# A change to a kernel

A Trainium2 kernel in Tile for eight cores. Each change is traced through the code before it is run; then its result is given, and at the end why.

## The inputs

From the reference program:

~~~python
kernel_name = 'mk_flamingo_gated_d1_seqx_r4_28e059'
~~~

The reference program's inputs, by name, type and shape, before any split over the cores:

~~~text
x: bfloat16 [16, 256, 512]
ctx_2048: bfloat16 [16, 256, 512]
g_xattn: bfloat16 [1]
g_ffn: bfloat16 [1]
L0_xattn_time_decay: bfloat16 [512]
L0_xattn_time_first: bfloat16 [512]
L0_ffn_router: bfloat16 [512, 8]
L0_ffn_w_up_gate: bfloat16 [8, 512, 704]
L0_ffn_w_down: bfloat16 [8, 352, 512]
L0_ffn_shared_w_up_gate: bfloat16 [512, 2816]
L0_ffn_shared_w_down: bfloat16 [1408, 512]
~~~

## The kernel

This version passes the check below.

~~~python
from concourse import bass, mybir
from concourse.masks import make_identity
from concourse.libnrt import TRN2_NUM_CORES_PER_NODE, PhysicalAddress, get_dma_mask_from_physical, logical_to_physical_core_id
AF = mybir.ActivationFunctionType
ALU = mybir.AluOpType
AX = mybir.AxisListType
F32 = mybir.dt.float32
BF = mybir.dt.bfloat16
U32 = mybir.dt.uint32
I32 = mybir.dt.int32
P = 128
D = 512
T = 256
E = 8
I = 352
J = 1408
CAP = 1280.0
SHIFT = 20.0
W = 130
NT = 15
NS = 12
NODE = TRN2_NUM_CORES_PER_NODE
def routes(node_id_4):
    phys = [logical_to_physical_core_id(lg, node_id_4, trn_type="TRN2") for lg in range(NODE)]
    return {phys[lg]: (lg % 8, phys[lg - lg % 8]) for lg in range(NODE)}
def input_shard_spec():
    c = ("core_a", "core_b", "hbm")
    return {"x": (c, None, None), "ctx_2048": (c, None, None)}
def kernel(tc, ins, outs):
    nc = tc.nc
    out = outs[0]
    pid = nc.partition_id()
    groups = [list(range(8))]
    with (
        tc.sbuf_pool(name="const", bufs=1) as cp,
        tc.sbuf_pool(name="wts", bufs=1) as wp,
        tc.sbuf_pool(name="wk", bufs=1) as sp,
        tc.sbuf_pool(name="wk2", bufs=2) as sp2,
        tc.sbuf_pool(name="wk4", bufs=3) as sp4,
        tc.psum_pool(name="ps", bufs=2) as pp,
    ):
        ep_cm = tc.sbuf_pool(name='early', bufs=1)
        ep = ep_cm.__enter__()
        x_sb = ep.tile([P, 4, D], BF, name="x_sb")
        v_sb = ep.tile([P, 4, D], BF, name="v_sb")
        td = cp.tile([P, 4], BF, name="td")
        tf = cp.tile([P, 4], BF, name="tf")
        gg = cp.tile([P, 2], BF, name="gg")
        rt = cp.tile([P, 4, E], BF, name="rt")
        for h in range(2):
            nc.sync.dma_start(out=x_sb[:, h, :], in_=ins["x"][0, h * P:(h + 1) * P, :])
        nc.sync.dma_start(out=td[:], in_=ins["L0_xattn_time_decay"][:].rearrange("(c p) -> p c", p=P))
        nc.sync.dma_start(out=tf[:], in_=ins["L0_xattn_time_first"][:].rearrange("(c p) -> p c", p=P))
        nc.sync.dma_start(out=x_sb[:, 2:4, :], in_=ins["x"][1].rearrange("(h p) d -> p h d", p=P))
        for b in range(2):
            nc.sync.dma_start(out=v_sb[:, 2 * b:2 * b + 2, :], in_=ins["ctx_2048"][b].rearrange("(h p) d -> p h d", p=P))
        nc.sync.dma_start(out=gg[:, 0:1], in_=ins["g_xattn"][:].unsqueeze(0).broadcast_to([P, 1]))
        nc.sync.dma_start(out=gg[:, 1:2], in_=ins["g_ffn"][:].unsqueeze(0).broadcast_to([P, 1]))
        nc.sync.dma_start(out=rt[:], in_=ins["L0_ffn_router"].rearrange("(c p) e -> p c e", p=P))
        wsu = wp.tile([P, 4, 2 * J], BF, name="wsu")
        for c in range(4):
            nc.sync.dma_start(out=wsu[:, c, :], in_=ins["L0_ffn_shared_w_up_gate"][c * P:(c + 1) * P, :])
        wsd = wp.tile([P, 11, D], BF, name="wsd")
        WU = 4 * 2 * I
        weu = wp.tile([P, E * WU], BF, name="weu")
        wed = wp.tile([P, E * 3 * D], BF, name="wed")
        xnd = nc.dram_tensor("xnd", [4 * P, D], BF)
        obuf = nc.dram_tensor("obuf", [NT * P, D], BF)
        loads = []
        for e in range(E):
            w3 = e * 3 * D
            for dst, src in ((weu[:, e * WU:(e + 1) * WU].rearrange("p (c m) -> p c m", c=4),
                              ins["L0_ffn_w_up_gate"][e].rearrange("(c p) m -> p c m", p=P)),
                             (wed[:, w3:w3 + 2 * D].rearrange("p (c d) -> p c d", c=2),
                              ins["L0_ffn_w_down"][e, 0:256, :].rearrange("(c p) d -> p c d", p=P)),
                             (wed[0:96, w3 + 2 * D:w3 + 3 * D], ins["L0_ffn_w_down"][e, 256:352, :])):
                loads.append(nc.sync.dma_start(out=dst, in_=src).ins)
        loads.append(nc.sync.dma_start(out=wsd[:], in_=ins["L0_ffn_shared_w_down"].rearrange("(c p) d -> p c d", p=P)).ins)
        nc.scalar.preload_act_table_set("natural_log_exp_and_others")
        nosync = mybir.DependencyInfo(mybir.DependencyClass.NoSync, mybir.DependencyReason.DATA)
        tp_cm = tc.sbuf_pool(name='tmp', bufs=2)
        tp = tp_cm.__enter__()
        zz = cp.tile([P, D], BF, name="zz")
        nc.vector.memset(zz[:], 0.0)
        idf = cp.tile([P, P], F32, name="idf")
        make_identity(nc, idf[:])
        idb = cp.tile([P, P], BF, name="idb")
        make_identity(nc, idb[:])
        epst = cp.tile([P, 1], F32, name="epst")
        nc.gpsimd.memset(epst[:], 1e-5)
        mh = cp.tile([P, 4], F32, name="mh")
        nc.gpsimd.memset(mh[:], -0.5)
        EEs = [tp.tile([P, 2, 2, 4, W], BF, name="EE") for b in range(2)]
        for EE in EEs:
            nc.gpsimd.memset(EE[:, :, :, :, 0:1], 0.0)
        ew = cp.tile([P, 4], F32, name="ew")
        nc.scalar.activation(ew[:], td[:], AF.Exp)
        nc.scalar.activation(ew[:], ew[:], AF.Exp, scale=-1.0)
        uab = cp.tile([P, 2, 4], F32, name="uab")
        nc.gpsimd.tensor_scalar(uab[:, 0, :], tf[:], -1.0, 0.0, op0=ALU.mult, op1=ALU.min)
        nc.gpsimd.tensor_scalar(uab[:, 1, :], tf[:], 0.0, None, op0=ALU.min)
        AB = cp.tile([P, 2, 4], F32, name="AB")
        ab_exp = nc.scalar.activation(AB[:], uab[:], AF.Exp)
        EW = ep.tile([P, 2, 4, W], F32, name="EW")
        for h in range(2):
            nc.gpsimd.tensor_copy(EW[:, h], ew[:].unsqueeze(2).broadcast_to([P, 4, W]))
            nc.gpsimd.memset(EW[:, h, :, 0:3 - h], 0.0)
        dg = ep.tile([P, 2, 4, P], BF, name="dg")
        for c in range(4):
            for j in range(2):
                nc.gpsimd.tensor_scalar(dg[:, j, c, :], idb[:], AB[:, j, c:c + 1], None, op0=ALU.mult)
        ltri = cp.tile([P, 8, 8], F32, name="ltri")
        nc.gpsimd.memset(ltri[:], 1.0)
        nc.gpsimd.affine_select(out=ltri[:], in_=ltri[:], pattern=[[1, 8], [-1, 8]], compare_op=ALU.is_gt,
                                fill=0.0, base=0, channel_multiplier=0)
        tri = cp.tile([P, P], BF, name="tri")
        nc.gpsimd.memset(tri[:], 1.0)
        nc.gpsimd.affine_select(out=tri[:], in_=tri[:], pattern=[[1, P]], compare_op=ALU.is_gt,
                                fill=0.0, base=0, channel_multiplier=-1)
        ones = cp.tile([P, P], BF, name="ones")
        nc.gpsimd.memset(ones[:], 1.0)
        iota8 = cp.tile([P, 8], F32, name="iota8")
        nc.gpsimd.iota(iota8[:], pattern=[[1, 8]], base=0, channel_multiplier=0, allow_small_or_imprecise_dtypes=True)
        iota16 = cp.tile([P, 16], F32, name="iota16")
        nc.gpsimd.iota(iota16[:], pattern=[[1, 16]], base=0, channel_multiplier=0, allow_small_or_imprecise_dtypes=True)
        iotap = cp.tile([P, 1], F32, name="iotap")
        nc.gpsimd.iota(iotap[:], pattern=[[0, 1]], base=0, channel_multiplier=1, allow_small_or_imprecise_dtypes=True)
        thr = cp.tile([P, 8, 4], F32, name="thr")
        nc.gpsimd.iota(thr[:], pattern=[[0, 8], [128, 4]], base=0, channel_multiplier=0, allow_small_or_imprecise_dtypes=True)
        ttc = cp.tile([P, 4, 2, 16], F32, name="ttc")
        nc.gpsimd.iota(ttc[:], pattern=[[1, 4], [0, 2], [0, 16]], base=0, channel_multiplier=0, allow_small_or_imprecise_dtypes=True)
        io1 = cp.tile([P, P], F32, name="io1")
        nc.gpsimd.iota(io1[:], pattern=[[1, P]], base=0, channel_multiplier=0, allow_small_or_imprecise_dtypes=True)
        iota128 = cp.tile([P, P], BF, name="iota128")
        nc.gpsimd.tensor_copy(iota128[:], io1[:])
        NX = 4
        Xb = [cp.tile([P, D], BF, name="Xb%d" % i) for i in range(NX)]
        for X in Xb:
            nc.gpsimd.memset(X[:], 0.0)
        x2 = sp.tile([P, 4, D], F32, name="x2")
        xnr = sp.tile([P, 4, D], BF, name="xnr")
        xnT = sp.tile([P, 4, 512], BF, name="xnT")
        lg = sp.tile([P, 4, E], F32, name="lg")
        hT = sp.tile([P, 11, 512], BF, name="hT")
        tg = cp.tile([P, 2], F32, name="tg")
        sync = mybir.DependencyInfo(mybir.DependencyClass.Sync, mybir.DependencyReason.DATA)
        def load_after(i, inst):
            tc.add_manual_dep(loads[i], inst.name, sync, reason="weights needed later")
        chain, pchain, achain = [], [], []
        def ordered(ch):
            def add(bi):
                if ch:
                    tc.add_manual_dep(bi.ins, ch[-1].name, nosync, reason="order of the WKV steps")
                ch.append(bi.ins)
                return bi
            return add
        dve, pool, act = ordered(chain), ordered(pchain), ordered(achain)
        achain.append(ab_exp.ins)
        last_exp = []
        warm = pp.tile([P, D], F32, name="warm", tag="pd")
        def keep_warm(n, after=None):
            for i in range(n):
                m = nc.tensor.matmul(warm[:], lhsT=zz[:, 0:P], rhs=zz[:], start=True, stop=True)
                if after is not None:
                    tc.add_manual_dep(m.ins, after.name, nosync, reason="between the WKV steps")
        mvs, rss, ks, vTs, vts, kTs, kms = [], [], [], [], [], {}, []
        for b in range(2):
            mvs.append(cp.tile([P, 2, 2], F32, name="mva%d" % b))
            rss.append(cp.tile([P, 2], F32, name="rsa%d" % b))
            ks.append(ks[0] if b else ep.tile([P, 2, D], F32, name="k_sb"))
            kms.append(cp.tile([P, 4], F32, name="km%d" % b))
            vTs.append(tp.tile([P, 4, T], BF, name="vs"))
        def ln_bn(b, h):
            st = sp2.tile([P, 6], F32, name="sta")
            dve(nc.vector.bn_stats(st[:], x_sb[:, 2 * b + h, :]))
            nc.vector.bn_aggr(mvs[b][:, h, :], st[:])
        def ln_rs(b):
            act(nc.scalar.activation(rss[b][:], mvs[b][:, :, 1], AF.Ln, bias=epst[:]))
            act(nc.scalar.activation(rss[b][:], rss[b][:], AF.Exp, scale=-0.5))
        def ln_k(b, h):
            dve(nc.vector.tensor_scalar(ks[b][:, h, :], x_sb[:, 2 * b + h, :], mvs[b][:, h, 0:1], rss[b][:, h:h + 1],
                                        op0=ALU.subtract, op1=ALU.mult))
        def ln_k_act(b, h):
            nm = sp2.tile([P, 1], F32, name="nma")
            dve(nc.vector.scalar_tensor_tensor(nm[:], mvs[b][:, h, 0:1], -1.0, rss[b][:, h:h + 1], op0=ALU.mult, op1=ALU.mult))
            act(nc.scalar.activation(ks[b][:, h, :], x_sb[:, 2 * b + h, :], AF.Identity, bias=nm[:], scale=rss[b][:, h:h + 1]))
        def v_t(b):
            vT = pp.tile([P, 4, T], BF, name="vT", tag="pa")
            for c in range(4):
                for h in range(2):
                    t = nc.tensor.transpose(vT[:, c, h * P:(h + 1) * P], v_sb[:, 2 * b + h, c * P:(c + 1) * P], idb[:])
            vts.append(vT)
            return t.ins
        def v_copy(b):
            act(nc.scalar.copy(vTs[b][:], vts[b][:]))
        def k_t(b):
            for cc in range(2):
                kTs[b, cc] = pp.tile([P, 2, 2, P], F32, name="kT", tag="pb" if b == 0 else "pc")
            for cc in range(2):
                for h in range(2):
                    for c2 in range(2):
                        c = 2 * cc + c2
                        t = nc.tensor.transpose(kTs[b, cc][:, c2, h, :], ks[b][:, h, c * P:(c + 1) * P], idf[:])
            return t.ins
        def k_max(b, cc):
            sl = slice(2 * cc, 2 * cc + 2)
            dve(nc.vector.tensor_reduce(kms[b][:, sl], kTs[b, cc][:].rearrange("p c h t -> p c (h t)"), axis=AX.X, op=ALU.max))
            dve(nc.vector.tensor_scalar(kms[b][:, sl], kms[b][:, sl], -1.0, SHIFT, op0=ALU.mult, op1=ALU.add))
        def k_exp(b, cc):
            for c2 in range(2):
                c = 2 * cc + c2
                last_exp.append(act(nc.scalar.activation(EEs[b][:, :, 0, c, 2:W], kTs[b, cc][:, c2], AF.Exp, bias=kms[b][:, c:c + 1])).ins)
        def wkv_ev(b, h):
            (dve if (b, h) == (0, 0) else pool)((nc.vector if (b, h) == (0, 0) else nc.gpsimd).tensor_mul(EEs[b][:, h, 1, :, 2:W], EEs[b][:, h, 0, :, 2:W], vTs[b][:, :, h * P:(h + 1) * P]))
        Ss, nds, xs, rs_ = {}, {}, {}, {}
        def wkv_scan(tt, a):
            b, h = tt // 2, tt % 2
            EE = EEs[b]
            src = EE[:, 0, a, :, 2:3] if h == 0 else Ss[tt - 1][:, a, :, W - 1:W]
            dve(nc.vector.tensor_copy(EE[:, h, a, :, 1:2], src))
            if a == 0:
                Ss[tt] = tp.tile([P, 2, 4, W], BF, name="S")
            S = Ss[tt]
            dve(nc.vector.tensor_tensor_scan(S[:, a].rearrange("p c t -> p (c t)"), EW[:, h].rearrange("p c t -> p (c t)"),
                                             EE[:, h, a].rearrange("p c t -> p (c t)"), 0.0, op0=ALU.mult, op1=ALU.add))
            ps = nds[tt, a] = pp.tile([P, D], F32, name="nd%d" % a, tag="pb")
            for c in range(4):
                nc.tensor.matmul(ps[:, c * P:(c + 1) * P], lhsT=S[:, a, c, 1:W - 1], rhs=dg[:, 0, c, :], start=True, stop=False)
                t = nc.tensor.matmul(ps[:, c * P:(c + 1) * P], lhsT=EE[:, h, a, c, 2:W], rhs=dg[:, 1, c, :], start=False, stop=True)
            if a == 0:
                r = rs_[tt] = tp.tile([P, D], F32, name="r")
                act(nc.scalar.activation(r[:], ps[:], AF.Ln))
                last_exp.append(act(nc.scalar.activation(r[:], r[:], AF.Exp, scale=-1.0)).ins)
            return t.ins
        def wkv_y(tt):
            r = rs_[tt]
            y = tp.tile([P, D], F32, name="y")
            dve(nc.vector.scalar_tensor_tensor(y[:], nds[tt, 1][:], tg[:, 0:1], r[:], op0=ALU.mult, op1=ALU.mult))
            if tt in (0, 3):
                dve(nc.vector.tensor_add(x2[:, tt, :], y[:], x_sb[:, tt, :]))
            else:
                pool(nc.gpsimd.tensor_add(x2[:, tt, :], y[:], x_sb[:, tt, :]))
        def wkv_bn(tt):
            mv = sp.tile([P, 1, 2], F32, name="mvb%d" % tt)
            st = sp2.tile([P, 6], F32, name="stb")
            dve(nc.vector.bn_stats(st[:], x2[:, tt, :]))
            dve(nc.vector.bn_aggr(mv[:, 0, :], st[:]))
            rs = sp.tile([P, 1], F32, name="rsb%d" % tt)
            dve(nc.vector.tensor_scalar_add(rs[:], mv[:, 0, 1:2], 1e-5))
            pool(nc.gpsimd.tensor_tensor(rs[:], rs[:], mh[:, 0:1], op=ALU.pow))
            xs[tt] = (mv, rs)
        def wkv_fin(tt):
            mv, rs = xs[tt]
            if tt in (0, 3):
                xn = dve(nc.vector.tensor_scalar(xnr[:, tt, :], x2[:, tt, :], mv[:, 0, 0:1], rs[:], op0=ALU.subtract, op1=ALU.mult))
                if tt == 3:
                    load_after(3 * 5, xn.ins)
            else:
                nm = sp2.tile([P, 1], F32, name="nmb")
                dve(nc.vector.scalar_tensor_tensor(nm[:], mv[:, 0, 0:1], -1.0, rs[:], op0=ALU.mult, op1=ALU.mult))
                act(nc.scalar.activation(xnr[:, tt, :], x2[:, tt, :], AF.Identity, bias=nm[:], scale=rs[:]))
            nc.gpsimd.dma_start(out=xnd[tt * P:(tt + 1) * P, :], in_=xnr[:, tt, :])
            xT = pp.tile([P, 4, P], BF, name="xT", tag="pa")
            for c in range(4):
                nc.tensor.transpose(xT[:, c, :], xnr[:, tt, c * P:(c + 1) * P], idb[:])
            nc.scalar.copy(xnT[:, :, tt * P:(tt + 1) * P], xT[:])
            lp = pp.tile([P, E], F32, name="lp", tag="pa")
            for c in range(4):
                nc.tensor.matmul(lp[:], lhsT=xnT[:, c, tt * P:(tt + 1) * P], rhs=rt[:, c, :], start=(c == 0), stop=(c == 3))
            nc.vector.tensor_copy(lg[:, tt, :], lp[:])
        def shared_up(tt, groups=((0, 4), (4, 4), (8, 3))):
            for j0, n in groups:
                gp = pp.tile([P, 4, P], F32, name="gp", tag="pc")
                up = pp.tile([P, 4, P], F32, name="up", tag="pd")
                for dst, off in ((gp, 0), (up, J)):
                    for j in range(n):
                        for c in range(4):
                            nc.tensor.matmul(dst[:, j, :], lhsT=wsu[:, c, off + (j0 + j) * P:off + (j0 + j + 1) * P],
                                             rhs=xnT[:, c, tt * P:(tt + 1) * P], start=(c == 0), stop=(c == 3))
                late = tt == 0 or (tt == 1 and j0 < 8)
                if late:
                    gc = sp.tile([P, 4, P], BF, name="gc%d_%d" % (tt, j0))
                    nc.scalar.copy(gc[:, 0:n, :], gp[:, 0:n, :])
                    gp = gc
                sg = sp2.tile([P, 4, P], BF, name="sg")
                si = nc.scalar.activation(sg[:, 0:n, :], gp[:, 0:n, :], AF.Silu)
                for le in last_exp[-1:]:
                    tc.add_manual_dep(si.ins, le.name, mybir.DependencyInfo(mybir.DependencyClass.NoSync, mybir.DependencyReason.DATA),
                                  reason="one activation table switch")
                hs = hT[:, j0:j0 + n, tt * P:(tt + 1) * P]
                if tt < 2:
                    nc.scalar.copy(hs, up[:, 0:n, :])
                    nc.gpsimd.tensor_mul(hs, sg[:, 0:n, :], hs)
                else:
                    m = nc.vector.tensor_mul(hs, sg[:, 0:n, :], up[:, 0:n, :])
                    tc.add_manual_dep(m.ins, xi_done[0].name, nosync, reason="the routed tiles wait for the slots")
        tail = ordered([])
        def shared_down(tt, dst):
            dp = pp.tile([P, D], F32, name="dp", tag="pb")
            for j in range(11):
                nc.tensor.matmul(dp[:], lhsT=hT[:, j, tt * P:(tt + 1) * P], rhs=wsd[:, j, :], start=(j == 0), stop=(j == 10))
            tail(nc.vector.scalar_tensor_tensor(dst, dp[:], tg[:, 1:2], x2[:, tt, :], op0=ALU.mult, op1=ALU.add))
        keep_warm(10)
        ln_bn(0, 0)
        ln_bn(0, 1)
        ln_rs(0)
        ln_k_act(0, 1)
        ln_k(0, 0)
        k_t(0)
        t = v_t(0)
        keep_warm(6, t)
        ln_bn(1, 0)
        ln_bn(1, 1)
        v_copy(0)
        ln_rs(1)
        for cc in range(2):
            k_max(0, cc)
            k_exp(0, cc)
        ln_k_act(1, 0)
        ln_k_act(1, 1)
        t = wkv_scan(0, 0)
        k_t(1)
        v_t(1)
        keep_warm(2, t)
        tq = cp.tile([P, 2], F32, name="tq")
        dve(nc.vector.tensor_scalar(tq[:], gg[:], 15.0, -15.0, op0=ALU.min, op1=ALU.max))
        act(nc.scalar.activation(tq[:], tq[:], AF.Exp, scale=2.0))
        v_copy(1)
        wkv_ev(0, 0)
        t = wkv_scan(0, 1)
        keep_warm(15, t)
        dve(nc.vector.tensor_scalar_add(tq[:], tq[:], 1.0))
        k_max(1, 0)
        k_exp(1, 0)
        dve(nc.vector.reciprocal(tq[:], tq[:]))
        dve(nc.vector.tensor_scalar(tg[:], tq[:], -2.0, 1.0, op0=ALU.mult, op1=ALU.add))
        wkv_ev(0, 1)
        wkv_y(0)
        wkv_bn(0)
        k_max(1, 1)
        k_exp(1, 1)
        wkv_fin(0)
        wkv_scan(1, 0)
        wkv_scan(1, 1)
        wkv_ev(1, 0)
        wkv_scan(2, 0)
        wkv_y(1)
        wkv_scan(2, 1)
        wkv_ev(1, 1)
        wkv_bn(1)
        wkv_scan(3, 0)
        wkv_fin(1)
        wkv_y(2)
        wkv_scan(3, 1)
        wkv_bn(2)
        wkv_y(3)
        wkv_fin(2)
        wkv_bn(3)
        wkv_fin(3)
        tp_cm.__exit__(None, None, None)
        ep_cm.__exit__(None, None, None)
        xi_done = []
        rp_cm = tc.sbuf_pool(name='rcv', bufs=1)
        rp = rp_cm.__enter__()
        m8 = sp.tile([P, 4, 8], F32, name="m8")
        i8 = sp.tile([P, 4, 8], U32, name="i8")
        TX = sp.tile([P, 4, 2, 3, 8], BF, name="TX")
        A = TX[:, :, :, 2, :]
        As = sp.tile([P, 4, 8], BF, name="As")
        C = sp.tile([P, 4, 8], F32, name="C")
        pr = sp.tile([P, 4, 2, 8], F32, name="pr")
        rk = sp.tile([P, 4, 2], F32, name="rk")
        P1 = sp.tile([P, 4, 2, P], BF, name="P1")
        cnt = sp.tile([P, 8], F32, name="cnt")
        ix = pp.tile([P, 3, 8], F32, name="ix", tag="pb")
        for t0, t1 in ((0, 2), (2, 4)):
            n = t1 - t0
            g = slice(t0, t1)
            for tt in range(t0, t1):
                nc.vector.max(m8[:, tt, :], lg[:, tt, :])
                nc.vector.max_index(i8[:, tt, :], m8[:, tt, :], lg[:, tt, :])
            nc.vector.tensor_tensor(A[:, g], iota8[:].unsqueeze(1).unsqueeze(1).broadcast_to([P, n, 2, 8]),
                                    i8[:, g, 0:2].unsqueeze(3).broadcast_to([P, n, 2, 8]), op=ALU.is_equal)
            nc.vector.tensor_add(As[:, g], A[:, g, 0, :], A[:, g, 1, :])
            cps = pp.tile([P, 3, 8], F32, name="cps", tag="pa")
            for i, tt in enumerate(range(t0, t1)):
                for t2 in range(tt):
                    nc.tensor.matmul(cps[:, i, :], lhsT=ones[:], rhs=As[:, t2, :], start=(t2 == 0), stop=False)
                nc.tensor.matmul(cps[:, i, :], lhsT=tri[:], rhs=As[:, tt, :], start=(tt == 0), stop=True)
            if t1 == 4:
                for tt in range(4):
                    nc.tensor.matmul(cps[:, 2, :], lhsT=ones[:], rhs=As[:, tt, :], start=(tt == 0), stop=(tt == 3))
            nc.vector.tensor_scalar(TX[:, g, :, 0, :], A[:, g], iotap[:], None, op0=ALU.mult)
            nc.vector.tensor_tensor(TX[:, g, :, 1, :], A[:, g], ttc[:, g, :, 0:8], op=ALU.mult)
            nc.vector.tensor_mul(pr[:, g], A[:, g], cps[:, 0:n, :].unsqueeze(2).broadcast_to([P, n, 2, 8]))
            nc.vector.tensor_reduce(rk[:, g], pr[:, g], axis=AX.X, op=ALU.add)
            for tt in range(t0, t1):
                for k in range(2):
                    nc.vector.tensor_scalar(P1[:, tt, k, :], iota128[:], rk[:, tt, k:k + 1], None, op0=ALU.is_equal)
                    nc.tensor.matmul(ix[:], lhsT=P1[:, tt, k, :], rhs=TX[:, tt, k], start=(tt + k == 0), stop=(tt + k == 4))
            nc.vector.tensor_copy(C[:, g], cps[:, 0:n, :])
            if t1 == 4:
                nc.vector.tensor_copy(cnt[:], cps[:, 2, :])
        def slot_tokens(ix, n, name):
            xa = sp.tile([P, 8], F32, name="xa" + name)
            xb = sp.tile([P, 8], F32, name="xb" + name)
            xl = sp.tile([P, 8], F32, name="xl" + name)
            xi = sp.tile([P, 8], I32, name="xi" + name)
            nc.vector.tensor_copy(xl[:, 0:n], ix[:, 0])
            nc.vector.scalar_tensor_tensor(xa[:, 0:n], ix[:, 1], 128.0, xl[:, 0:n], op0=ALU.mult, op1=ALU.add)
            nc.vector.tensor_scalar(xb[:, 0:n], ix[:, 2], -65536.0, 65536.0, op0=ALU.mult, op1=ALU.add)
            return nc.vector.tensor_add(xi[:, 0:n], xa[:, 0:n], xb[:, 0:n]), xi
        last, xi_a = slot_tokens(ix, 8, "a")
        xi_done.append(last.ins)
        g4 = sp.tile([P, 8, 3], F32, name="g4")
        nt = sp.tile([P, 8], F32, name="nt")
        nc.vector.tensor_tensor(g4[:], cnt[:].unsqueeze(2).broadcast_to([P, 8, 3]), thr[:, :, 1:4], op=ALU.is_gt)
        nc.vector.tensor_reduce(nt[:], g4[:], axis=AX.X, op=ALU.add)
        tm = sp.tile([P, 8, 8], F32, name="tm")
        nc.vector.tensor_mul(tm[:], ltri[:], nt[:].unsqueeze(1).broadcast_to([P, 8, 8]))
        tb = sp.tile([P, 8], F32, name="tb")
        nc.vector.tensor_reduce(tb[:], tm[:], axis=AX.X, op=ALU.add)
        nc.vector.tensor_scalar_add(tb[:], tb[:], 8.0)
        te = sp.tile([P, 8], F32, name="te")
        nc.vector.tensor_add(te[:], tb[:], nt[:])
        ge = sp.tile([P, 16, 8], F32, name="ge")
        nc.vector.tensor_tensor(ge[:], te[:].unsqueeze(1).broadcast_to([P, 16, 8]),
                                iota16[:].unsqueeze(2).broadcast_to([P, 16, 8]), op=ALU.is_le)
        et = sp.tile([P, 16], F32, name="et")
        nc.vector.tensor_reduce(et[:], ge[:], axis=AX.X, op=ALU.add)
        eti = sp.tile([P, 16], I32, name="eti")
        nc.vector.tensor_single_scalar(eti[:, 0:15], et[:, 0:15], 7.0, op=ALU.min)
        nc.vector.tensor_copy(eti[:, 15:16], te[:, 7:8])
        gj = sp.tile([P, 4, 2, 3], F32, name="gj")
        jj = sp.tile([P, 4, 2], F32, name="jj")
        rp_ = sp.tile([P, 4, 2], F32, name="rp_")
        nc.vector.tensor_tensor(gj[:], rk[:].unsqueeze(3).broadcast_to([P, 4, 2, 3]),
                                thr[:, :, 1:4].rearrange("p (a b) c -> p a b c", b=2), op=ALU.is_ge)
        nc.vector.tensor_reduce(jj[:], gj[:], axis=AX.X, op=ALU.add)
        nc.vector.scalar_tensor_tensor(rp_[:], jj[:], -128.0, rk[:], op0=ALU.mult, op1=ALU.add)
        tx = sp.tile([P, 8], F32, name="tx")
        nc.vector.scalar_tensor_tensor(tx[:], tb[:], -1.0, iota8[:], op0=ALU.add, op1=ALU.subtract)
        tl = sp.tile([P, 4, 2], F32, name="tl")
        nc.vector.tensor_mul(pr[:], A, tx[:].unsqueeze(1).unsqueeze(1).broadcast_to([P, 4, 2, 8]))
        nc.vector.tensor_reduce(tl[:], pr[:], axis=AX.X, op=ALU.add)
        nc.vector.tensor_mul(tl[:], tl[:], gj[:, :, :, 0])
        nc.vector.tensor_add(tl[:], tl[:], jj[:])
        nc.vector.tensor_tensor(tl[:], tl[:], i8[:, :, 0:2], op=ALU.add)
        slo = sp.tile([P, 4, 2], I32, name="slo")
        nc.vector.scalar_tensor_tensor(slo[:], tl[:], 128.0, rp_[:], op0=ALU.mult, op1=ALU.add)
        T1 = sp.tile([P, 4, 2, 3, 7], BF, name="T1")
        nc.vector.tensor_tensor(T1[:, :, :, 2, :], iota16[:, 8:15].unsqueeze(1).unsqueeze(1).broadcast_to([P, 4, 2, 7]),
                                tl[:].unsqueeze(3).broadcast_to([P, 4, 2, 7]), op=ALU.is_equal)
        nc.vector.tensor_scalar(T1[:, :, :, 0, :], T1[:, :, :, 2, :], iotap[:], None, op0=ALU.mult)
        nc.vector.tensor_tensor(T1[:, :, :, 1, :], T1[:, :, :, 2, :], ttc[:, :, :, 0:7], op=ALU.mult)
        P2 = rp.tile([P, 4, 2, P], BF, name="P2")
        def extra_slots():
            ix2 = pp.tile([P, 3, 7], F32, name="ix2", tag="pa")
            for tt in range(4):
                for k in range(2):
                    nc.vector.tensor_scalar(P2[:, tt, k, :], iota128[:], rp_[:, tt, k:k + 1], None, op0=ALU.is_equal)
                    nc.tensor.matmul(ix2[:], lhsT=P2[:, tt, k, :], rhs=T1[:, tt, k], start=(tt + k == 0), stop=(tt + k == 4))
            return slot_tokens(ix2, 7, "b")[1]
        def stage_x(t, st):
            st["e"] = t if t < 8 else nc.tensor.value_load(eti[0:1, t:t + 1], min_val=0, max_val=7)
            xi = xi_a[:, t:t + 1] if t < 8 else xi_b[0][:, t - 8:t - 7]
            X = Xb[t % NX]
            g = nc.gpsimd.indirect_dma_start(out=X[:], out_offset=None, in_=xnd[:, :],
                                             in_offset=bass.IndirectOffsetOnAxis(xi, 0),
                                             bounds_check=4 * P - 1, oob_is_err=False)
            if t in (2, 4, 5):
                load_after(3 * {2: 6, 4: 7, 5: 8}[t], g.ins)
            xp = pp.tile([P, 4, P], BF, name="xp", tag="pa")
            for c in range(4):
                nc.tensor.transpose(xp[:, c, :], X[:, c * P:(c + 1) * P], idb[:])
            st["XT"] = XT = sp4.tile([P, 4, P], BF, name="XT")
            nc.vector.tensor_copy(XT[:], xp[:])
        def cols(e, size, off, n):
            return slice(e * size + off, e * size + off + n) if isinstance(e, int) else bass.ds(e * size + off, n)
        def stage_gu(st):
            e, XT = st["e"], st["XT"]
            gp = pp.tile([P, I], F32, name="gp", tag="pc")
            up = pp.tile([P, I], F32, name="up", tag="pd")
            for dst, off in ((gp, 0), (up, I)):
                for c in range(4):
                    nc.tensor.matmul(dst[:], lhsT=XT[:, c, :], rhs=weu[:, cols(e, WU, c * 2 * I + off, I)], start=(c == 0), stop=(c == 3))
            sg = sp4.tile([P, I], BF, name="sgr")
            nc.scalar.activation(sg[:], gp[:], AF.Silu)
            st["hE"] = hE = sp4.tile([P, I], BF, name="hE")
            nc.vector.tensor_mul(hE[:], sg[:], up[:])
        def stage_t(st):
            hE = st["hE"]
            hp = pp.tile([P, 3, P], BF, name="hp", tag="pa")
            for j in range(3):
                n = 128 if j < 2 else 96
                nc.tensor.transpose(hp[:n, j, :], hE[:, j * P:j * P + n], idb[:])
            st["hX"] = hX = sp4.tile([P, 3, P], BF, name="hX")
            nc.vector.tensor_copy(hX[:, 0:2], hp[:, 0:2])
            nc.vector.tensor_copy(hX[:96, 2], hp[:96, 2])
        def stage_d(t, st):
            e, hX = st["e"], st["hX"]
            dp = pp.tile([P, D], F32, name="dp", tag="pb")
            for j in range(3):
                n = 128 if j < 2 else 96
                nc.tensor.matmul(dp[:], lhsT=hX[:n, j, :], rhs=wed[:n, cols(e, 3 * D, j * D, D)], start=(j == 0), stop=(j == 2))
            O = sp4.tile([P, D], BF, name="O")
            nc.scalar.copy(O[:], dp[:])
            nc.sync.dma_start(out=obuf[t * P:(t + 1) * P, :], in_=O[:])
        def steps(t0, t1, i, st):
            if t0 <= i < t1:
                st[i] = {}
                stage_x(i, st[i])
            if t0 <= i - 1 < t1:
                stage_gu(st[i - 1])
            if t0 <= i - 2 < t1:
                stage_t(st[i - 2])
            if t0 <= i - 3 < t1:
                stage_d(i - 3, st[i - 3])
        def routed(t0, t1):
            st = {}
            for i in range(t0, t1 + 3):
                steps(t0, t1, i, st)
        def capacity():
            allc = sp.tile([P, 8, 8], F32, name="allc")
            with tc.collective(replica_groups=groups, shared_outs=[allc[:]], sems=1) as cc:
                (recv,) = cc.sems
                inc = cc.remote_dma_broadcast_einops(allc[:], cnt[:], remote_sem=recv, repeat="R p f -> S p R f")
                cc.wait_inc(recv, inc, acquire=[allc[:]])
            gm = sp.tile([P, 8, 8], F32, name="gm")
            nc.vector.tensor_mul(gm[:], allc[:].rearrange("p r e -> p e r"),
                                 ltri[:, bass.ds(pid, 1), :].broadcast_to([P, 8, 8]))
            G = sp.tile([P, 8], F32, name="G")
            nc.vector.tensor_reduce(G[:], gm[:], axis=AX.X, op=ALU.add)
            val = sp.tile([P, 4, 8], F32, name="val")
            nc.vector.tensor_add(val[:], C[:], G[:].unsqueeze(1).broadcast_to([P, 4, 8]))
            nc.vector.tensor_single_scalar(val[:], val[:], CAP, op=ALU.is_lt)
            w = sp.tile([P, 4, 2], F32, name="w")
            dl = sp.tile([P, 4], F32, name="dl")
            nc.vector.tensor_sub(dl[:], m8[:, :, 0], m8[:, :, 1])
            nc.scalar.activation(dl[:], dl[:], AF.Tanh, scale=0.5)
            nc.vector.tensor_scalar(w[:, :, 0], dl[:], 0.5, 0.5, op0=ALU.mult, op1=ALU.add)
            nc.vector.tensor_scalar(w[:, :, 1], dl[:], -0.5, 0.5, op0=ALU.mult, op1=ALU.add)
            vk = sp.tile([P, 4, 2], F32, name="vk")
            nc.vector.tensor_mul(pr[:], A[:], val[:].unsqueeze(2).broadcast_to([P, 4, 2, 8]))
            nc.vector.tensor_reduce(vk[:], pr[:], axis=AX.X, op=ALU.add)
            nc.vector.tensor_mul(w[:], w[:], vk[:])
            nc.vector.tensor_scalar(w[:], w[:], tg[:, 1:2], None, op0=ALU.mult)
            return w
        xi_b = []
        st = {}
        shared_up(0)
        shared_up(1)
        shared_up(2, ((0, 4), (4, 4)))
        for i in range(NS):
            if i == 0:
                shared_up(2, ((8, 3),))
            if i == 1:
                shared_up(3, ((0, 4),))
            if i == 3:
                xi_b.append(extra_slots())
                w = capacity()
            if i == 11:
                shared_down(0, x2[:, 0, :])
            steps(0, NS, i, st)
        ntot = nc.values_load(eti[0:1, 15:16], min_val=0, max_val=NT)
        ov = out.rearrange("(r b) (h p) d -> p r (b h) d", r=8, p=P)
        every = [rp.tile([P, 8, D], BF, name="every%d" % tt) for tt in range(4)]
        same = routes(0) == routes(1)
        with tc.collective(replica_groups=groups, shared_outs=[t[:] for t in every], sems=4) as cc:
            O2 = {}
            def choices(tt, tiles):
                for k in range(2):
                    O2[tt, k] = rp.tile([P, D], BF, name="O%d_%d" % (tt, k))
                    nc.gpsimd.indirect_dma_start(out=O2[tt, k][:], out_offset=None, in_=obuf[0:tiles * P, :],
                                                 in_offset=bass.IndirectOffsetOnAxis(slo[:, tt, k:k + 1], 0),
                                                 bounds_check=tiles * P - 1, oob_is_err=False)
            def combine(tt):
                tail(nc.vector.scalar_tensor_tensor(x2[:, tt, :], O2[tt, 0][:], w[:, tt, 0:1], x2[:, tt, :], op0=ALU.mult, op1=ALU.add))
                tail(nc.vector.scalar_tensor_tensor(O2[tt, 1][:], O2[tt, 1][:], w[:, tt, 1:2], x2[:, tt, :], op0=ALU.mult, op1=ALU.add))
            def send(tt):
                for arm in tc.SwitchCoreId([mybir.EngineType.Pool], n=NODE if same else 4 * NODE):
                    me = arm.pa.phys
                    rank, root = routes(arm.node_id_4 & 1)[me]
                    pa = PhysicalAddress.from_phys(root)
                    mask = get_dma_mask_from_physical(me, root)
                    cc.remote_dma(every[tt][:, rank, :], O2[tt, 1][:], remote_sem=cc.sems[tt], pid=pa.pnc,
                                  routing_id=pa.rid, dma_engine_mask=mask)
                    if rank == 0:
                        phys = {r: p for p, (r, q) in routes(arm.node_id_4 & 1).items() if q == root}
                        n = sum(bin(get_dma_mask_from_physical(phys[r], root)).count("1") for r in range(8))
                        cc.wait_inc(cc.sems[tt], n, acquire=[every[tt][:]])
                        if tt == 0:
                            nc.gpsimd.dma_start(out=ov[:, :, tt, :], in_=every[tt][:])
            choices(0, 8)
            combine(0)
            shared_up(3, ((4, 4), (8, 3)))
            send(0)
            for i in range(12, NS + 3):
                steps(0, NS, i, st)
            shared_down(1, x2[:, 1, :])
            with tc.If(ntot > NS):
                routed(NS, NS + 1)
                with tc.If(ntot > NS + 1):
                    routed(NS + 1, NT)
            for tt in range(1, 4):
                choices(tt, NT)
            combine(1)
            for tt in range(2, 4):
                shared_down(tt, x2[:, tt, :])
                combine(tt)
            for tt in range(1, 4):
                send(tt)
            with tc.If(pid < 1):
                for tt in range(1, 4):
                    nc.sync.dma_start(out=ov[:, :, tt, :], in_=every[tt][:])
        rp_cm.__exit__(None, None, None)
~~~

## The check

Each version is built for the chip and then run in the instruction-level simulator with its race detector on. The run must end, and the outputs must be finite and agree with the reference within bounds. A version can fail by a data race, a semaphore race, a deadlock, NaN or inf, wrong values, a read of memory that it has not written, or a refusal by the build. The simulator fills memory that was never written with NaN and refuses most reads of bytes that still belong to an earlier tile. Tile gives a tile its slot at its first write; tiles of one tag take their slots in the order in which the code first writes them, while other ready work may be reordered; a deadlock over slots is found when the kernel is built. The race detector takes semaphore waits and drains, with what follows from them, as order. Queue order serves between TensorE's matmuls and transposes, except in the row-tile case below; on another engine it does not order a compute instruction's write after an earlier compute instruction's read, whatever the distance. It also counts as data races, when nothing orders them, two engines on one PSUM bank and 32-partition quadrant, reads included; two matmuls from different row tiles of one tiling mode into one bank and quadrant; and two Pool instructions in which different Q7 cores both read or both write the same 16 partitions, the cores being counted from each operand's start partition. A wait on an engine's compute instruction covers its earlier compute instructions. Most reads of SBUF or PSUM bytes last written under another tensor's name are refused, padding included.

## Change 1, to the kernel above

~~~diff
--- before.py
+++ after.py
@@ -18,7 +18,7 @@
 SHIFT = 20.0
 W = 130
 NT = 15
-NS = 12
+NS = 11
 NODE = TRN2_NUM_CORES_PER_NODE
 def routes(node_id_4):
     phys = [logical_to_physical_core_id(lg, node_id_4, trn_type="TRN2") for lg in range(NODE)]
@@ -213,6 +213,7 @@
         def wkv_ev(b, h):
             (dve if (b, h) == (0, 0) else pool)((nc.vector if (b, h) == (0, 0) else nc.gpsimd).tensor_mul(EEs[b][:, h, 1, :, 2:W], EEs[b][:, h, 0, :, 2:W], vTs[b][:, :, h * P:(h + 1) * P]))
         Ss, nds, xs, rs_ = {}, {}, {}, {}
+        first_nd, first_xt, first_lp, up_mm = {}, {}, {}, []
         def wkv_scan(tt, a):
             b, h = tt // 2, tt % 2
             EE = EEs[b]
@@ -225,7 +226,9 @@
                                              EE[:, h, a].rearrange("p c t -> p (c t)"), 0.0, op0=ALU.mult, op1=ALU.add))
             ps = nds[tt, a] = pp.tile([P, D], F32, name="nd%d" % a, tag="pb")
             for c in range(4):
-                nc.tensor.matmul(ps[:, c * P:(c + 1) * P], lhsT=S[:, a, c, 1:W - 1], rhs=dg[:, 0, c, :], start=True, stop=False)
+                m = nc.tensor.matmul(ps[:, c * P:(c + 1) * P], lhsT=S[:, a, c, 1:W - 1], rhs=dg[:, 0, c, :], start=True, stop=False)
+                if c == 0:
+                    first_nd[tt, a] = m.ins
                 t = nc.tensor.matmul(ps[:, c * P:(c + 1) * P], lhsT=EE[:, h, a, c, 2:W], rhs=dg[:, 1, c, :], start=False, stop=True)
             if a == 0:
                 r = rs_[tt] = tp.tile([P, D], F32, name="r")
@@ -251,7 +254,7 @@
             xs[tt] = (mv, rs)
         def wkv_fin(tt):
             mv, rs = xs[tt]
-            if tt in (0, 3):
+            if tt in (0, 1, 3):
                 xn = dve(nc.vector.tensor_scalar(xnr[:, tt, :], x2[:, tt, :], mv[:, 0, 0:1], rs[:], op0=ALU.subtract, op1=ALU.mult))
                 if tt == 3:
                     load_after(3 * 5, xn.ins)
@@ -262,12 +265,17 @@
             nc.gpsimd.dma_start(out=xnd[tt * P:(tt + 1) * P, :], in_=xnr[:, tt, :])
             xT = pp.tile([P, 4, P], BF, name="xT", tag="pa")
             for c in range(4):
-                nc.tensor.transpose(xT[:, c, :], xnr[:, tt, c * P:(c + 1) * P], idb[:])
+                m = nc.tensor.transpose(xT[:, c, :], xnr[:, tt, c * P:(c + 1) * P], idb[:])
+                if c == 0:
+                    first_xt[tt] = m.ins
             nc.scalar.copy(xnT[:, :, tt * P:(tt + 1) * P], xT[:])
             lp = pp.tile([P, E], F32, name="lp", tag="pa")
             for c in range(4):
-                nc.tensor.matmul(lp[:], lhsT=xnT[:, c, tt * P:(tt + 1) * P], rhs=rt[:, c, :], start=(c == 0), stop=(c == 3))
+                m = nc.tensor.matmul(lp[:], lhsT=xnT[:, c, tt * P:(tt + 1) * P], rhs=rt[:, c, :], start=(c == 0), stop=(c == 3))
+                if c == 0:
+                    first_lp[tt] = m.ins
             nc.vector.tensor_copy(lg[:, tt, :], lp[:])
+        tail, down = ordered([]), ordered([])
         def shared_up(tt, groups=((0, 4), (4, 4), (8, 3))):
             for j0, n in groups:
                 gp = pp.tile([P, 4, P], F32, name="gp", tag="pc")
@@ -275,8 +283,9 @@
                 for dst, off in ((gp, 0), (up, J)):
                     for j in range(n):
                         for c in range(4):
-                            nc.tensor.matmul(dst[:, j, :], lhsT=wsu[:, c, off + (j0 + j) * P:off + (j0 + j + 1) * P],
+                            m = nc.tensor.matmul(dst[:, j, :], lhsT=wsu[:, c, off + (j0 + j) * P:off + (j0 + j + 1) * P],
                                              rhs=xnT[:, c, tt * P:(tt + 1) * P], start=(c == 0), stop=(c == 3))
+                            up_mm.append(m.ins)
                 late = tt == 0 or (tt == 1 and j0 < 8)
                 if late:
                     gc = sp.tile([P, 4, P], BF, name="gc%d_%d" % (tt, j0))
@@ -293,13 +302,19 @@
                     nc.gpsimd.tensor_mul(hs, sg[:, 0:n, :], hs)
                 else:
                     m = nc.vector.tensor_mul(hs, sg[:, 0:n, :], up[:, 0:n, :])
+                    if tt == 3 and j0 < 8:
+                        tail(m)
                     tc.add_manual_dep(m.ins, xi_done[0].name, nosync, reason="the routed tiles wait for the slots")
-        tail = ordered([])
-        def shared_down(tt, dst):
+        def shared_down(tt, dst, cols=slice(0, D)):
             dp = pp.tile([P, D], F32, name="dp", tag="pb")
-            for j in range(11):
-                nc.tensor.matmul(dp[:], lhsT=hT[:, j, tt * P:(tt + 1) * P], rhs=wsd[:, j, :], start=(j == 0), stop=(j == 10))
-            tail(nc.vector.scalar_tensor_tensor(dst, dp[:], tg[:, 1:2], x2[:, tt, :], op0=ALU.mult, op1=ALU.add))
+            js = list(range(4)) + [8, 9, 10] + list(range(4, 8))
+            for j in js:
+                m = nc.tensor.matmul(dp[:, cols], lhsT=hT[:, j, tt * P:(tt + 1) * P], rhs=wsd[:, j, cols], start=(j == js[0]), stop=(j == js[-1]))
+                if tt == 3:
+                    down(m)
+            if dst is not None:
+                tail(nc.vector.scalar_tensor_tensor(dst, dp[:, cols], tg[:, 1:2], x2[:, tt, cols], op0=ALU.mult, op1=ALU.add))
+            return dp
         keep_warm(10)
         ln_bn(0, 0)
         ln_bn(0, 1)
@@ -461,8 +476,7 @@
                     nc.vector.tensor_scalar(P2[:, tt, k, :], iota128[:], rp_[:, tt, k:k + 1], None, op0=ALU.is_equal)
                     nc.tensor.matmul(ix2[:], lhsT=P2[:, tt, k, :], rhs=T1[:, tt, k], start=(tt + k == 0), stop=(tt + k == 4))
             return slot_tokens(ix2, 7, "b")[1]
-        def stage_x(t, st):
-            st["e"] = t if t < 8 else nc.tensor.value_load(eti[0:1, t:t + 1], min_val=0, max_val=7)
+        def rows(t):
             xi = xi_a[:, t:t + 1] if t < 8 else xi_b[0][:, t - 8:t - 7]
             X = Xb[t % NX]
             g = nc.gpsimd.indirect_dma_start(out=X[:], out_offset=None, in_=xnd[:, :],
@@ -470,6 +484,11 @@
                                              bounds_check=4 * P - 1, oob_is_err=False)
             if t in (2, 4, 5):
                 load_after(3 * {2: 6, 4: 7, 5: 8}[t], g.ins)
+        def stage_x(t, st):
+            if t < NS:
+                rows(t)
+            st["e"] = t if t < 8 else nc.tensor.value_load(eti[0:1, t:t + 1], min_val=0, max_val=7)
+            X = Xb[t % NX]
             xp = pp.tile([P, 4, P], BF, name="xp", tag="pa")
             for c in range(4):
                 nc.tensor.transpose(xp[:, c, :], X[:, c * P:(c + 1) * P], idb[:])
@@ -496,7 +515,7 @@
                 nc.tensor.transpose(hp[:n, j, :], hE[:, j * P:j * P + n], idb[:])
             st["hX"] = hX = sp4.tile([P, 3, P], BF, name="hX")
             nc.vector.tensor_copy(hX[:, 0:2], hp[:, 0:2])
-            nc.vector.tensor_copy(hX[:96, 2], hp[:96, 2])
+            st["copy"] = nc.vector.tensor_copy(hX[:96, 2], hp[:96, 2]).ins
         def stage_d(t, st):
             e, hX = st["e"], st["hX"]
             dp = pp.tile([P, D], F32, name="dp", tag="pb")
@@ -550,23 +569,25 @@
         st = {}
         shared_up(0)
         shared_up(1)
-        shared_up(2, ((0, 4), (4, 4)))
+        shared_up(2)
+        for m, k in ((first_nd[1, 0], 3), (first_nd[1, 1], 14), (first_nd[2, 0], 26), (first_nd[2, 1], 47), (first_xt[1], 81),
+                     (first_nd[3, 0], 92), (first_nd[3, 1], 98), (first_xt[2], 141)):
+            tc.add_manual_dep(m, up_mm[k].name, nosync, reason="the scan takes that long")
         for i in range(NS):
-            if i == 0:
-                shared_up(2, ((8, 3),))
             if i == 1:
-                shared_up(3, ((0, 4),))
+                shared_up(3, ((8, 3),))
             if i == 3:
                 xi_b.append(extra_slots())
                 w = capacity()
-            if i == 11:
-                shared_down(0, x2[:, 0, :])
             steps(0, NS, i, st)
         ntot = nc.values_load(eti[0:1, 15:16], min_val=0, max_val=NT)
         ov = out.rearrange("(r b) (h p) d -> p r (b h) d", r=8, p=P)
-        every = [rp.tile([P, 8, D], BF, name="every%d" % tt) for tt in range(4)]
+        H = D // 2
+        A_, B_, F_ = slice(0, H), slice(H, D), slice(0, D)
+        units = [(0, F_), (1, F_), (2, F_), (3, A_), (3, B_)]
+        every = [rp.tile([P, 8, cs.stop - cs.start], BF, name="every%d" % u) for u, (tt, cs) in enumerate(units)]
         same = routes(0) == routes(1)
-        with tc.collective(replica_groups=groups, shared_outs=[t[:] for t in every], sems=4) as cc:
+        with tc.collective(replica_groups=groups, shared_outs=[t[:] for t in every], sems=len(units)) as cc:
             O2 = {}
             def choices(tt, tiles):
                 for k in range(2):
@@ -574,43 +595,65 @@
                     nc.gpsimd.indirect_dma_start(out=O2[tt, k][:], out_offset=None, in_=obuf[0:tiles * P, :],
                                                  in_offset=bass.IndirectOffsetOnAxis(slo[:, tt, k:k + 1], 0),
                                                  bounds_check=tiles * P - 1, oob_is_err=False)
-            def combine(tt):
-                tail(nc.vector.scalar_tensor_tensor(x2[:, tt, :], O2[tt, 0][:], w[:, tt, 0:1], x2[:, tt, :], op0=ALU.mult, op1=ALU.add))
-                tail(nc.vector.scalar_tensor_tensor(O2[tt, 1][:], O2[tt, 1][:], w[:, tt, 1:2], x2[:, tt, :], op0=ALU.mult, op1=ALU.add))
-            def send(tt):
+            def add(tt, k, cs=F_, dst=None):
+                if dst is None:
+                    dst = x2[:, tt, cs]
+                return tail(nc.vector.scalar_tensor_tensor(dst, O2[tt, k][:, cs], w[:, tt, k:k + 1], x2[:, tt, cs], op0=ALU.mult, op1=ALU.add))
+            def final(tt, cs):
+                dp = shared_down(tt, None, cs)
+                tail(nc.vector.scalar_tensor_tensor(O2[tt, 1][:, cs], dp[:, cs], tg[:, 1:2], x2[:, tt, cs], op0=ALU.mult, op1=ALU.add))
+            def store(u, own, part=None):
+                tt, cs = units[u]
+                if u == 0:
+                    nc.sync.dma_start(out=ov[:, :, tt, part], in_=every[u][:, :, part])
+                elif own:
+                    nc.sync.dma_start(out=ov[:, 0, tt, cs], in_=O2[tt, 1][:, cs])
+                else:
+                    nc.sync.dma_start(out=ov[:, 1:, tt, cs], in_=every[u][:, 1:, :])
+            def send(u):
                 for arm in tc.SwitchCoreId([mybir.EngineType.Pool], n=NODE if same else 4 * NODE):
                     me = arm.pa.phys
                     rank, root = routes(arm.node_id_4 & 1)[me]
                     pa = PhysicalAddress.from_phys(root)
                     mask = get_dma_mask_from_physical(me, root)
-                    cc.remote_dma(every[tt][:, rank, :], O2[tt, 1][:], remote_sem=cc.sems[tt], pid=pa.pnc,
-                                  routing_id=pa.rid, dma_engine_mask=mask)
+                    if rank or u == 0:
+                        cc.remote_dma(every[u][:, rank, :], O2[units[u][0], 1][:, units[u][1]], remote_sem=cc.sems[u], pid=pa.pnc,
+                                      routing_id=pa.rid, dma_engine_mask=mask)
                     if rank == 0:
                         phys = {r: p for p, (r, q) in routes(arm.node_id_4 & 1).items() if q == root}
-                        n = sum(bin(get_dma_mask_from_physical(phys[r], root)).count("1") for r in range(8))
-                        cc.wait_inc(cc.sems[tt], n, acquire=[every[tt][:]])
-                        if tt == 0:
-                            nc.gpsimd.dma_start(out=ov[:, :, tt, :], in_=every[tt][:])
+                        n = sum(bin(get_dma_mask_from_physical(phys[r], root)).count("1") for r in range(u > 0, 8))
+                        cc.wait_inc(cc.sems[u], n, acquire=[every[u][:]])
             choices(0, 8)
-            combine(0)
-            shared_up(3, ((4, 4), (8, 3)))
-            send(0)
-            for i in range(12, NS + 3):
+            for t in range(NS, NT):
+                rows(t)
+            for i in range(NS, NS + 3):
                 steps(0, NS, i, st)
-            shared_down(1, x2[:, 1, :])
+            m = add(0, 0)
+            tc.add_manual_dep(m.ins, st[NS - 1]["copy"].name, nosync, reason="the tiles come first")
+            add(0, 1)
             with tc.If(ntot > NS):
                 routed(NS, NS + 1)
                 with tc.If(ntot > NS + 1):
                     routed(NS + 1, NT)
             for tt in range(1, 4):
                 choices(tt, NT)
-            combine(1)
-            for tt in range(2, 4):
-                shared_down(tt, x2[:, tt, :])
-                combine(tt)
-            for tt in range(1, 4):
-                send(tt)
+            final(0, F_)
+            for tt in range(1, 3):
+                add(tt, 0)
+                add(tt, 1)
+                final(tt, F_)
+            shared_up(3, ((0, 4),))
+            add(3, 0)
+            add(3, 1)
+            shared_up(3, ((4, 4),))
+            for cs in (A_, B_):
+                final(3, cs)
+            for u in range(5):
+                send(u)
             with tc.If(pid < 1):
-                for tt in range(1, 4):
-                    nc.sync.dma_start(out=ov[:, :, tt, :], in_=every[tt][:])
+                store(0, False, A_)
+                store(1, True)
+                store(0, False, B_)
+                for u, own in ((1, False), (2, False), (2, True), (3, True), (4, True), (3, False), (4, False)):
+                    store(u, own)
         rp_cm.__exit__(None, None, None)
~~~

### Trace

1. Hunks in order.
 - `NS` goes from 12 to 11.
 - `first_nd`, `first_xt`, `first_lp`, `up_mm` record TensorE instructions.
 - `wkv_fin(1)` normalises on VectorE, not ScalarE.
 - `tail` moves up, `down` is new, and two tt=3 multiplies join `tail`.
 - `shared_down` takes a column slice, order 0-3, 8-10, 4-7 (tag `pb`).
 - `stage_x` is split into `rows` (gather into `Xb`) and the rest; `st["copy"]` is kept.
 - `shared_up(2)` now runs wholly before the loop; eight NoSync edges go from `first_nd` matmuls and `first_xt` transposes to `up_mm[k]`.
 - `every` becomes five tiles with five semaphores; the root sends itself only unit 0.
 - The gathers for 11..14 come before the If; combine, send and store are rewritten.

2. Do the eight edges close a cycle? `shared_up(0)` gives 16+16, 16+16, 12+12 matmuls: `up_mm` 0..87. tt=1 runs 88..175, its second group 120..151. So 3, 14, 26, 47 and 81 belong to tt=0 and need only `xnT` columns 0:128 from `wkv_fin(0)`. 92, 98 and 141 belong to tt=1 and need `wkv_fin(1)`.

3. The edge `first_nd[3, 0]` after 92 needs `wkv_fin(1)` to finish without `nd(3,0)`. In code order `wkv_scan(3, 0)` precedes `wkv_fin(1)`, and its ScalarE `Ln` in `achain` reads `nd(3,0)`. Had `wkv_fin(1)` kept its `act(...)`, it would follow that `Ln` and the circle would close. With `if tt in (0, 1, 3)` it is in the `dve` chain instead, after scan (3,0)'s copy and scan. Those read `EE` and `S[2]`, not `nd(3,0)`. Its `nc.scalar.copy` out of `xT` is outside `achain`. No circle there.

4. `S[3]` is the fourth tile of a two-slot tag and takes `S[1]`'s slot, freed by `nd(1,0)` and `nd(1,1)`. Those wait on 3 and 14 only.

5. Slots under the edges. Tag `pc`: `kT(1,0)`, `kT(1,1)`, then `gp` 0, 1, 2... `gp` 0 and 1 need `k_exp(1, 0)` and `k_exp(1, 1)`, both before scan (1,0) in `achain`. Tag `pd`: `warm`, `up` 0, `up` 1; the last `keep_warm` follows scan (0,1).
 The first five groups are `late`, so `gp` is freed by the copy to `gc`, and `up` by `nc.scalar.copy(hs, up...)`. Neither waits on the Silu, which is held until after `last_exp[-1]`, the exp of scan (3,0). 141 lies in the fifth group, so it is reached without any Silu.
 The first unlate group, tt=1 j0=8, starts at 152, beyond every edge.

6. Tag `pa` order is `vT` twice, then `xT0, lp0, xT1, lp1, xT2...`. `xT1` after 81 needs the third group, which uses no `pa`. `xT2` after 141 needs `xT1` only. Tag `pb`: `nd(3,1)` takes `nd(2,1)`'s slot, freed by `wkv_y(2)`, which follows `wkv_fin(1)` on VectorE. All go forward.

7. Could a read of `xnT` columns of tile 0 be tied to later writes of tile 3? The bytes are disjoint. Dependency granularity inside a tile is the builder's and not printed, but the `gc` copies for tt=0 only make sense if these reads run ahead of the later scans. The verdict does not rest on a false overlap.

8. Gathers. `rows(t)` runs in `stage_x` for t<11, then for 11, 12, 13, 14 into `Xb` 3, 0, 1, 2. The last readers of those were the transposes of tiles 7, 8, 9, 10, all written in the loop before. Four tiles, four buffers: no gather overwrites another before the If reads it. Index columns `t - 8` are 3..6 of the 7 written by `extra_slots` at i=3. Out-of-range rows leave `Xb` at the memset or older finite rows.

9. Tiles. Loop i=0..10, then `range(11, 14)` finishes 8, 9 and 10: i=11 does gu(10), t(9), d(8); i=12 sets `st[10]["copy"]`; i=13 does d(10). The key exists when `add(0, 0)` is tied to it. `ntot > 11` runs tile 11 and `ntot > 12` runs 12..14, so every tile below `ntot` is computed before `choices(1..3, NT)`.

10. Arithmetic. The old form put tg·shared + x2 first, then the two choices. Now `add` 0 and 1 accumulate into `x2`, and `final` writes dp·tg + x2 into `O2[tt, 1]`, already consumed by `add(tt, 1)`. Same sum. Operands: one PSUM input, one SBUF tensor, an fp32 scalar: legal.

11. `shared_down`: 11 indices, start at 0, stop at 7. Halves A and B use separate `dp` tiles, hence separate banks, so B's start cannot clear A's bits; the Trainium skill's PSUM page puts the clearing at one bank by quadrants. `hT` for tt=3: group 8 at i=1, groups 0 and 4 before `final(3, ...)`. Written before read.

12. `tail` order: add 0, final 0, adds and finals 1 and 2, multiply j0=0, adds 3, multiply j0=4, final A, final B. Each multiply's `sg` and `up` come from matmuls that need nothing later in the chain. `dp` slots rotate behind earlier finals.

13. Communication. `every` bytes: 3×8192 + 2×4096 = 32768, equal to 4×8192. Unit 0: eight senders, `range(0, 8)`. Units 1..4: ranks 1..7 send, `range(1, 8)`; `True` acts as 1. Each unit has its own semaphore, so no wait can be met by another unit's increments. Non-root ranks call no `cc.wait_inc` in `send`; the root's waits on Pool hold up no peer.

14. Is the unwritten `every[u][:, 0, :]`, u>0, read? `store` reads `every[u][:, 1:, :]` and takes row 0 from `O2[tt, 1][:, cs]`. Unit 0 has all eight rows and is stored as A_ and B_. The calls cover 0 A/B, and 1 to 4 both own and rest. Shapes [P,7,512], [P,7,256] and [P,512] match `ov`.

15. Race on `O2[3, 1]`: final B writes columns 256:512 while unit 3's send reads 0:256; the bytes are disjoint. Names `add`, `rows`, `cols` shadow nothing used in their scopes.

16. No fault was found. The riskiest piece is `nd(3,0)` after `up_mm[92]`, closed by `if tt in (0, 1, 3)`; the riskiest new access is the partly filled `every[u]`, closed by `every[u][:, 1:, :]`. The version should pass, with the residual doubt in a build-time cycle from the edges.

Verdict before the run: it passes the check (chance of passing: 80 in 100).

### Result

The version passed the check.

## Why change 1 passed

A near version produced NaN or inf:

~~~text
concourse.bass_interp.WorkerFailure: Worker process crashed during simulation: 1 (exit code 1), 2 (exit code 1), 3 (exit code 1), 4 (exit code 1), 5 (exit code 1), 6 (exit code 1), 7 (exit code 1), 8 (exit code 1)
Worker 1 raised bass_rust.NonfiniteError: obuf has 7168 nan elements, 10.9375% of the runs that the gather moves
(The other workers' errors are in this exception's `raised`, and on stderr.)
~~~

From that version to this one (the hunks that bear on the fault; 12 others are left out):

~~~diff
--- before.py
+++ after.py
@@ -19,5 +19,5 @@
 W = 130
 NT = 15
-NS = 10
+NS = 11
 NODE = TRN2_NUM_CORES_PER_NODE
 def routes(node_id_4):
@@ -584,19 +617,19 @@
                     pa = PhysicalAddress.from_phys(root)
                     mask = get_dma_mask_from_physical(me, root)
-                    cc.remote_dma(every[tt][:, rank, :], O2[tt, 1][:], remote_sem=cc.sems[tt], pid=pa.pnc,
-                                  routing_id=pa.rid, dma_engine_mask=mask)
+                    if rank or u == 0:
+                        cc.remote_dma(every[u][:, rank, :], O2[units[u][0], 1][:, units[u][1]], remote_sem=cc.sems[u], pid=pa.pnc,
+                                      routing_id=pa.rid, dma_engine_mask=mask)
                     if rank == 0:
                         phys = {r: p for p, (r, q) in routes(arm.node_id_4 & 1).items() if q == root}
-                        n = sum(bin(get_dma_mask_from_physical(phys[r], root)).count("1") for r in range(8))
-                        cc.wait_inc(cc.sems[tt], n, acquire=[every[tt][:]])
-                        if tt == 0:
-                            nc.gpsimd.dma_start(out=ov[:, :, tt, :], in_=every[tt][:])
+                        n = sum(bin(get_dma_mask_from_physical(phys[r], root)).count("1") for r in range(u > 0, 8))
+                        cc.wait_inc(cc.sems[u], n, acquire=[every[u][:]])
             choices(0, 8)
-            combine(0)
-            shared_up(3, ((4, 4), (8, 3)))
-            send(0)
+            for t in range(NS, NT):
+                rows(t)
             for i in range(NS, NS + 3):
                 steps(0, NS, i, st)
-            shared_down(1, x2[:, 1, :])
+            m = add(0, 0)
+            tc.add_manual_dep(m.ins, st[NS - 1]["copy"].name, nosync, reason="the tiles come first")
+            add(0, 1)
             with tc.If(ntot > NS):
                 routed(NS, NS + 1)
~~~

The place where it could most easily have broken is `choices(0, 8)`, which gathers rows of `obuf[0:1024]` and so needs the stores of tiles 0 to 7 before it in the code. `steps` runs `stage_d(i - 3, ...)` at trip i, so the loop `for i in range(NS)` stores tiles up to `NS - 4` before the gather.

With `NS = 11` the last trip, i=10, stores tile 7, exactly the last one needed. With the old `NS = 12` the loop reached tile 8.

The near version has `NS = 10`: its loop ends at i=9 with tile 6. Tile 7's `stage_d` came only at i=10, in `for i in range(NS, NS + 3)`, after the gather, so Tile treats that store as a later write. Rows 896 to 1023 of `obuf` were NaN when gathered.

The message fits: 7168 elements are 14 rows of 512, and 10.9375% makes the whole 65536, one gather of 128 rows. The likely rows are those of the 14 tokens of tile 0 sent to expert 7 by one of the two choices. Which choice is not printed.

Eight tiles suffice for tt=0: its 128 tokens have ranks at most 127, so their slots stay below 1024. The deciding rule, that a read sees the stores coded before it, follows from the code and the message.

On a chip. No chip run of this version is shown, and a pass in the simulator leaves that open.

The trace in hindsight. The forecast was right, but no step checked what decides this case. Step 9 counts tiles only "before `choices(1..3, NT)`" and never asks whether `choices(0, 8)` finds tile 7 stored; its trip table implies d(7) at i=10, the last trip before that gather.

Step 13 is false in "the root's waits on Pool hold up no peer": `cc.wait_inc` by default executes nothing and itself holds no engine; later accesses of the buffers in `acquire=` wait.

Step 7 rests on a guess about dependency granularity. The passing run settles the doubt in step 16 about a build-time cycle from the eight edges. The counts in steps 2, 5, 8 and 13 recompute as stated.

To carry over. When the trip count of a software-pipelined loop changes, recount which tile's last stage has been issued at every later read of its output, including the early gather that reads only the first tiles.
